# A change to a kernel

A Trainium2 kernel in raw Bass. Each change is traced through the code before it is run; then its result is given, and at the end why.

## The inputs

From the reference program:

~~~python
kernel_name = 'mk_gps_d1_gnn_r8_dd13a8'
~~~

The reference program's inputs, by name, type and shape:

~~~text
x: float32 [6250, 256]
src: int32 [100000]
dst: int32 [100000]
L0_gnn_W_in: float32 [256, 256]
L0_gnn_b_in: float32 [256]
L0_gnn_W_out: float32 [256, 256]
L0_gnn_b_out: float32 [256]
L0_gnn_W_ih: float32 [768, 512]
L0_gnn_b_ih: float32 [768]
L0_gnn_W_hh: float32 [768, 256]
L0_gnn_b_hh: float32 [768]
L0_mix_Wq: float32 [256, 256]
L0_mix_bq: float32 [256]
L0_mix_Wk: float32 [256, 256]
L0_mix_bk: float32 [256]
L0_mix_Wv: float32 [256, 256]
L0_mix_bv: float32 [256]
L0_mix_Wfc: float32 [256, 256]
L0_mix_bfc: float32 [256]
L0_ffn_Wg: float32 [256, 8]
L0_ffn_bg: float32 [8]
L0_ffn_W1: float32 [8, 256, 512]
L0_ffn_b1: float32 [8, 512]
L0_ffn_W2: float32 [8, 512, 256]
L0_ffn_b2: float32 [8, 256]
~~~

## The kernel

This version passes the check below. Parts that the changes do not touch are left out, as marked.

~~~python
import concourse.bass as bass
from concourse import mybir
from contextlib import ExitStack
F32 = mybir.dt.float32
F32R = mybir.dt.float32r
F16 = mybir.dt.float16
I32 = mybir.dt.int32
U32 = mybir.dt.uint32
U16 = mybir.dt.uint16
ALU = mybir.AluOpType
ACT = mybir.ActivationFunctionType
AX = mybir.AxisListType
P = 128
NODES = 6250
D = 256
NBLK = -(-NODES // P)
TAIL = NODES - (NBLK - 1) * P
EDGES = 100000
EP = 125
EC = EDGES // EP
HEADS = 8
DK = D // HEADS
NEXP = 8
HID = 512
EPS = 1e-5
UNIT = 2
RING = 4
def whole(n, m):
    return -(-n // m) * m
CHUNKS = 2
CC = EC // CHUNKS
ETILES = whole((EP * CC + NBLK * (P - 1)) // P, UNIT * RING)
ROUNDS = ETILES // (UNIT * RING)
# ... lines 34 to 39 stand in the diff
    def __init__(self, sem):
        self.sem, self.n = sem, 0
    def after(self, eng, ins):
        self.n += 1
        ins.then_inc(self.sem, 1)
        eng.wait_ge(self.sem, self.n)
def constants(nc, T, s):
    with nc.Block() as block:
        @block.gpsimd
        def _(pool):
# ... lines 50 to 61 left out
            c.after(pool, nc.gpsimd.iota(T.ramp_i[:, :], pattern=[[1, ETILES]], base=0,
# ... lines 63 to 65 left out
def rstd_steps(nc, dve, c, st, mean, rstd, tmp):
# ... lines 67 to 70 left out
    c.after(dve, nc.vector.tensor_tensor(rstd, ve, vo, ALU.add))
    c.after(dve, nc.vector.tensor_scalar(mean, mean, 0.5, None, ALU.mult))
    c.after(dve, nc.vector.tensor_tensor(tmp, tmp, tmp, ALU.mult))
    c.after(dve, nc.vector.tensor_scalar(rstd, rstd, 1.0 / D, EPS, ALU.mult, ALU.add))
    c.after(dve, nc.vector.scalar_tensor_tensor(out=rstd, in0=tmp, scalar=0.25, in1=rstd,
                                                op0=ALU.mult, op1=ALU.add))
class Gate:
    def __init__(self, passed):
        self.passed = passed
    def wait(self, eng, sem, value):
        eng.wait_ge(sem, value)
        eng.sem_inc(self.passed, 1)
def behind(b, n):
    return not isinstance(b, int) or b >= n
def pairs(n, eng, body, first=0):
    m = (n - first) // 2
    if m:
        with eng.Fori(0, m) as j:
            for k in range(2):
                body(j * 2 + (first + k), k)
    if (n - first) % 2:
        body(n - 1, 0)
def normalise(nc, A, T, s):
    ctx = ExitStack()
    with ctx:
        def sb(name, shape, dt=F32):
            return ctx.enter_context(nc.sbuf_tensor(name, shape, dt))
        X = sb("X", [P, NBLK, D])
# ... lines 99 to 112 stand in the diff
        def _(sp):
            for g in range(NBLK // NG):
                b0, n = g * NG, NG if g < NBLK // NG - 1 else NG - 1
                sp.dma_start(X[:, b0:b0 + n, :],
# ... lines 117 to 122 stand in the diff
            sp.dma_start(A.xs_dram.rearrange("(b p) f -> p b f", p=P), X[:, :, :]).then_inc(stored, 16)
            sp.wait_ge(stored, 32)
        @block.scalar
        def _(act):
            act.wait_ge(var_ok, 1)
            nc.scalar.activation(tmp[:, :], tmp[:, :], ACT.Sqrt).then_inc(sd_ok, 1)
# ... lines 129 to 137 stand in the diff
            nc.gpsimd.tensor_tensor(X[:, :, :], X[:, :, :], XN[:, :, :], ALU.add).then_inc(xs_ok, 1)
        @block.vector
        def _(dve):
            c = Count(chain)
            nc.vector.memset(X[:, NBLK - 1, :], 0.0).then_inc(tail_clear, 1)
            nc.vector.tensor_scalar(xhi[:, :, D:ACOLS], T.ones16[:, 0:4].rearrange("p (a b) -> p a b", a=2),
                                    1.0, None, ALU.mult).then_inc(gram_used, 2)
            for g in range(NBLK // NG):
# ... lines 146 to 148 left out
                with dve.Fori(g * NG, g * NG + NG) as b:
                    nc.vector.bn_stats(st[:, bass.ds(b, 1), :].rearrange("p o f -> p (o f)"),
                                       X[:, bass.ds(b, 1), :].rearrange("p o f -> p (o f)")).then_inc(stats, 1)
# ... lines 152 to 156 left out
            with dve.Fori(0, NBLK) as b:
                nc.vector.tensor_scalar(XN[:, bass.ds(b, 1), :], X[:, bass.ds(b, 1), :],
                                        mean[:, bass.ds(b, 1)], rstd[:, bass.ds(b, 1)],
                                        ALU.subtract, ALU.mult).then_inc(xn_ok, 1)
            def low(b, k):
                dve.wait_ge(hi_ok, b + 1)
                nc.vector.tensor_tensor(xlo[:, k, :], XN[:, bass.ds(b, 1), :].rearrange("p o f -> p (o f)"),
                                        xhi[:, k, 0:D].bitcast(F32), ALU.subtract).then_inc(lo_ok, 1)
            pairs(NBLK, dve, low)
# ... lines 166 to 168 left out
        def _(pe):
            for f in range(2):
                nc.tensor.matmul(pg[:, f, 0:ACOLS], T.zeros16[:, 0:P], T.zeros16[:, 0:ACOLS], start=True, stop=False)
            def gram(b, k):
                pe.wait_ge(lo_ok, b + 1)
                for f in range(2):
# ... lines 175 to 177 left out
                    last = nc.tensor.matmul(pg[:, f, 0:D], hi, xlo[:, k, :], start=False, stop=False)
                last.then_inc(gram_used, 1)
            pairs(NBLK, pe, gram)
            for f in range(2):
                last = nc.tensor.matmul(pg[:, f, 0:ACOLS], T.zeros16[:, 0:P], T.zeros16[:, 0:ACOLS], start=False, stop=True)
            last.then_inc(mm, 1)
def part(w, o, q, n=1):
    start, width, first = ((0, 2 * D, 0), (12 * D, D, 0), (16 * D, 2 * D, 4))[o]
    v = w[:, start + (q - first) * width:start + (q - first + n) * width]
    return v.rearrange("p (q c) -> p q c", q=n) if n > 1 else v
def weights(nc, A, T, W, s):
    ctx = ExitStack()
    with ctx:
        def sb(name, shape, dt=F32):
            return ctx.enter_context(nc.sbuf_tensor(name, shape, dt))
        G = T.gram
# ... lines 194 to 210 left out
        pw = ctx.enter_context(nc.psum_tensor("pw", [P, 4, 512], F32))
        NPIECE = 5
        PIECE = WCOLS // NPIECE
# ... lines 214 to 225 left out
        def _(act):
            def load(dst, src):
                act.dma_start(dst, src).then_inc(w_in, 16)
# ... lines 229 to 245 left out
            for q in range(NPIECE):
                cols = slice(q * PIECE, (q + 1) * PIECE)
                nc.scalar.activation(W.hi[:, cols], WF[:, cols], ACT.Copy).then_inc(split_hi, 1)
        @block.vector
        def _(dve):
# ... lines 251 to 256 left out
            def evict(after_mm, *copies):
                dve.wait_ge(mm, after_mm)
                for ins in copies:
                    last = ins()
                last.then_inc(ev, 1)
# ... lines 262 to 289 left out
            for q in range(NPIECE):
                dve.wait_ge(split_hi, q + 1)
                cols = slice(q * PIECE, (q + 1) * PIECE)
                nc.vector.tensor_tensor(W.lo[:, cols], WF[:, cols], W.hi[:, cols].bitcast(F32), ALU.subtract)
        @block.tensor
        def _(pe):
            def product(out_parts, lhs, rhs):
                for a, out in enumerate(out_parts):
                    for k, r in enumerate(rhs):
                        last = nc.tensor.matmul(out, lhs[k][a], r, start=k == 0, stop=k == len(rhs) - 1)
                last.then_inc(mm, 1)
# ... lines 301 to 304 left out
            for f in range(2):
                last = nc.tensor.matmul(pw[0:1, 0, f * P:(f + 1) * P], G[:, f, D:D + 1], T.ident[:, :], start=True, stop=True)
            last.then_inc(mm, 1)
# ... lines 308 to 326 left out
class Sort:
    def __init__(self, nc, ctx, s, name, parts, cols, bins, tiles, counted, merged, per, groups):
        def sb(n, shape, dt=F32):
            return ctx.enter_context(nc.sbuf_tensor(f"{name}_{n}", shape, dt))
        self.parts, self.cols, self.bins, self.tiles = parts, cols, bins, tiles
        self.n_count, self.n_merge, self.per, self.n_group = counted, merged, per, groups
        self.key = sb("key", [P, cols], F16)
# ... lines 334 to 340 stand in the diff
        self.rest16 = sb("rest16", [P, cols], F16)
        self.pos = sb("pos", [P, cols])
        self.part0 = sb("part0", [P, cols])
        self.part1 = sb("part1", [P, cols])
        self.low, self.col = self.colsum, self.before
        self.total_i = sb("total_i", [P, 1], I32)
        self.ntiles = sb("ntiles", [P, 1])
        self.ntiles16 = sb("ntiles16", [P, 1], F16)
        self.base = sb("base", [P, 1])
        self.end = sb("end", [P, 1])
        self.past = sb("past", [P, tiles], F16)
        self.to_slot = sb("to_slot", [P, 2, per, 2, P], F16)
        self.to_tile = sb("to_tile", [P, 2, per, tiles], F16)
        self.pa = ctx.enter_context(nc.psum_tensor(f"{name}_pa", [P, 512], F32))
        self.pt = ctx.enter_context(nc.psum_tensor(f"{name}_pt", [P, 512], F32))
        self.pp = [ctx.enter_context(nc.psum_tensor(f"{name}_pp{k}", [P, 512], F32)) for k in range(2)]
        self.masked, self.used, self.counted, self.tiled, self.based, self.split, self.placed, \
            self.merged, self.pasts, self.tabled, self.chain, self.cleared, self.hots, self.hot_used, self.done = (
                s(f"{name}_{n}") for n in ("masked", "used", "counted", "tiled", "based", "split",
                                           "placed", "merged", "pasts", "tabled", "chain", "cleared",
                                           "hots", "hot_used", "done"))
# ... lines 362 to 370 stand in the diff
        R = self.R
        n = R.parts
        return self.nc.vector.tensor_scalar(R.mask[0:n, k, :], R.key[0:n, :], self.T.ramp32[0:n, bass.ds(b, 1)],
                                            None, ALU.is_equal).then_inc(R.masked, 1)
    def count(self, ch, b, k):
        R = self.R
        self.dve.wait_ge(R.used, b + (ch * R.n_count + 1))
        self.mask(b, k)
    def bases(self, ch, table, table_base):
# ... lines 380 to 386 stand in the diff
        nc.vector.tensor_copy(R.ntiles16[:, :], R.ntiles[:, :]).then_inc(R.tiled, 1)
        c.after(dve, nc.vector.tensor_tensor(R.before[:, :], R.before[:, :], R.colsum[:, :], ALU.subtract))
        dve.wait_ge(R.based, ch + 1)
        c.after(dve, nc.vector.tensor_scalar(R.base[:, :], R.pa[:, 0:1], float(P), None, ALU.mult))
        c.after(dve, nc.vector.tensor_tensor(R.end[:, :], R.pa[:, 0:1], R.ntiles[:, :], ALU.add))
        nc.vector.tensor_scalar(R.past[:, :], T.ramp16[:, 0:R.tiles], R.end[:, 0:1], None, ALU.is_ge).then_inc(R.pasts, 1)
        c.after(dve, nc.vector.tensor_scalar(R.slot_i[:, :], R.before[:, :], R.base[:, 0:1], None, ALU.add))
        c.after(dve, nc.vector.tensor_scalar(R.tile_i[:, :], R.slot_i[:, :], 7, None, ALU.arith_shift_right))
        c.after(dve, nc.vector.tensor_scalar(R.slot_i[:, :], R.slot_i[:, :], P - 1, None, ALU.bitwise_and))
        c.after(dve, nc.vector.tensor_copy(R.tile16[:, :], R.tile_i[:, :]))
        nc.vector.tensor_copy(R.rest16[:, :], R.slot_i[:, :]).then_inc(R.split, 1)
        self.mask(0, 0)
        dve.wait_ge(R.tabled, ch + 1)
        c.after(dve, nc.vector.tensor_scalar(table, R.pt[0:1, 0:R.tiles], float(R.bins - 1), float(table_base), ALU.min, ALU.add))
    def merge(self, ch, b, k):
        R = self.R
        n, done = R.parts, ch * R.n_merge
        self.dve.wait_ge(R.merged, b + (done + 2))
        self.mask(b + 1, 1 - k)
        self.T.gate_dve.wait(self.dve, R.placed, b + (done + 1))
        self.nc.vector.copy_predicated(R.pos[0:n, :], R.mask[0:n, k, :].bitcast(U16),
                                       R.pp[k][0:n, 0:R.cols]).then_inc(R.merged, 1)
    def slots(self, ch):
        nc, dve, R, c = self.nc, self.dve, self.R, self.c
        dve.wait_ge(R.merged, (ch + 1) * R.n_merge + 2)
        c.after(dve, nc.vector.tensor_copy(R.slot_i[:, :], R.pos[:, :]))
        c.after(dve, nc.vector.tensor_scalar(R.tile_i[:, :], R.slot_i[:, :], P - 1, None, ALU.bitwise_and))
# ... lines 414 to 416 left out
    def spread(self, ch, g, col, n, k):
        nc, R, T = self.nc, self.R, self.T
        m = R.parts
        self.dve.wait_ge(R.hot_used, g + (ch * R.n_group + 1))
        for j in range(n):
            e = bass.ds(col + j, 1)
            for q, part_q in enumerate((R.part0, R.part1)):
                nc.vector.tensor_scalar(R.to_slot[0:m, k, j, q, :], T.ramp16[0:m, 0:P], R.low[0:m, e],
                                        part_q[0:m, e], ALU.is_equal, ALU.mult)
            last = nc.vector.tensor_scalar(R.to_tile[0:m, k, j, :], T.ramp16[0:m, 0:R.tiles], R.col[0:m, e],
                                           None, ALU.is_equal)
        last.then_inc(R.hots, 1)
class SortPE:
    def __init__(self, nc, pe, T, R):
        self.nc, self.pe, self.T, self.R = nc, pe, T, R
# ... lines 432 to 436 left out
    def count(self, ch, b, k):
        R, n = self.R, self.R.parts
        self.T.gate_pe.wait(self.pe, R.masked, b + (self.masks(ch) + 1))
        self.nc.tensor.matmul(R.pa[:, 0:R.cols], self.T.colsel[0:n, bass.ds(63 - b, P)],
                              R.mask[0:n, k, :], start=False, stop=False).then_inc(R.used, 1)
    def masks(self, ch):
        return ch * (self.R.n_count + 1 + self.R.n_merge)
    def bases(self, ch):
        nc, pe, R, T = self.nc, self.pe, self.R, self.T
        self.empty(R.pa[:, 0:R.cols], False).then_inc(R.counted, 1)
# ... lines 447 to 452 left out
    def merge(self, ch, b, k):
        nc, pe, R, T = self.nc, self.pe, self.R, self.T
        n = R.parts
        pe.wait_ge(R.masked, b + (self.masks(ch) + R.n_count + 1))
        pe.wait_ge(R.merged, b + (ch * R.n_merge + 1))
        out = R.pp[k][0:n, 0:R.cols]
        nc.tensor.matmul(out, T.ident128[:, bass.ds(b, 1)].to_broadcast([P, n]), R.tile16[:, :], start=True, stop=False)
        nc.tensor.matmul(out, T.ident1[:, bass.ds(b, 1)].to_broadcast([P, n]), R.rest16[:, :], start=False, stop=False)
        nc.tensor.matmul(out, T.upper[0:n, 0:n], R.mask[0:n, k, :], start=False, stop=True).then_inc(R.placed, 1)
    def open_spread(self, ch):
        R = self.R
        self.pe.wait_ge(R.merged, (ch + 1) * R.n_merge + 2)
        for q in range(2):
            self.empty(R.pp[q][:, 0:R.tiles], True)
    def spread(self, ch, g, n, k):
        R, m = self.R, self.R.parts
        self.pe.wait_ge(R.hots, g + (ch * R.n_group + 1))
        for j in range(n):
            for q in range(2):
                last = self.nc.tensor.matmul(R.pp[q][:, 0:R.tiles], R.to_slot[0:m, k, j, q, :],
                                             R.to_tile[0:m, k, j, :], start=False, stop=False)
        last.then_inc(R.hot_used, 1)
    def close_spread(self):
# ... lines 476 to 488 stand in the diff
        with eng.Fori(start, start + n) as i:
            for q in range(RING):
                u = i * RING + (q - start * RING)
                step(u, q)
                if unit:
# ... lines 494 to 511 stand in the diff
    with ctx:
        def sb(name, shape, dt=F32):
# ... lines 514 to 541 stand in the diff
                for q in range(RING):
                    n = i * RING + q
                    T.gate_pool.wait(pool, idx_ok, n + 1)
# ... lines 545 to 556 stand in the diff
                nc.scalar.copy(idx_st[:, q, :], src).then_inc(idx_ok, 1)
            def one_hot(ch, n, q):
                act.wait_ge(pe_done, n + (RING - 1))
                for g in range(UNIT):
                    t = n * UNIT + (g - ch * ETILES)
                    last = nc.scalar.activation(apart[:, q % 2, g, :], T.ramp32[:, :], ACT.Square,
                                                bias=minus[:, ch % 2, bass.ds(t, 1)])
                last.then_inc(apart_ok, 1)
                act.wait_ge(apart_ok, n + 1)
                nc.scalar.activation(hot[:, q % 2, :, :], apart[:, q % 2, :, :], ACT.Relu, bias=one[:, :],
                                     scale=-1.0).then_inc(hot_ok, 1)
            for ch in range(NCH):
                with act.Fori(ch * ROUNDS, (ch + 1) * ROUNDS - 1) as i:
                    for q in range(RING):
                        n = i * RING + q
                        one_hot(ch, n, q)
                        t = (n + RING) * UNIT - ch * ETILES
                        stage(i, q, other[:, ch % 2, bass.ds(t, UNIT)])
                i = (ch + 1) * ROUNDS - 1
                if ch + 1 < NCH:
                    act.wait_ge(decoded, ch + 2)
                for q in range(RING):
                    one_hot(ch, i * RING + q, q)
                    if ch + 1 < NCH:
                        stage(i, q, other[:, 1 - ch % 2, q * UNIT:(q + 1) * UNIT])
# ... lines 582 to 603 stand in the diff
                    c.after(dve, nc.vector.tensor_scalar(u, oth, (1 << LOW) - 1, None, ALU.bitwise_and))
                    c.after(dve, nc.vector.tensor_copy(R.part0[0:EP, :], u))
                    c.after(dve, nc.vector.tensor_scalar(u, tgt, P - 1, 2, ALU.bitwise_and, ALU.logical_shift_left))
# ... lines 607 to 612 stand in the diff
                @staticmethod
                def end(ch):
                    u, v = work[:, :], other[:, ch % 2, :]
                    dve.wait_ge(R.done, ch + 1)
                    if ch >= 2:
                        dve.wait_ge(idx_ok, (ch - 1) * UNITS + RING)
                        dve.wait_ge(hot_ok, (ch - 1) * UNITS)
                    c.after(dve, nc.vector.tensor_copy(u, R.pp[1][:, 0:ETILES]))
                    c.after(dve, nc.vector.tensor_scalar(v, u, 3, None, ALU.bitwise_and))
                    c.after(dve, nc.vector.scalar_tensor_tensor(
                        out=other[:, ch % 2, :], in0=v, scalar=float(1 << LOW), in1=R.pp[0][:, 0:ETILES],
                        op0=ALU.mult, op1=ALU.add))
                    c.after(dve, nc.vector.tensor_scalar(u, u, 2, None, ALU.arith_shift_right))
                    nc.vector.tensor_scalar(minus[:, ch % 2, :], u, -1.0, float(P), ALU.mult, ALU.add).then_inc(decoded, 1)
                    dve.wait_ge(decoded, ch + 1)
            def adder(ch):
                def add(n, q):
                    _, blks = nc.values_load_multi_w_load_instructions(
                        table[0:1, ch % 2, bass.ds(n * UNIT - ch * ETILES, UNIT)], engines=(mybir.EngineType.DVE,),
# ... lines 632 to 634 left out
                    for g in range(UNIT):
                        dve.wait_ge(added, n * UNIT + (g + 2 * UNIT))
                        a = acc[:, bass.ds(blks[g] * ACOLS, ACOLS)]
                        nc.vector.tensor_tensor(a, a, ps[:, q % 2, g, 0:ACOLS], ALU.add).then_inc(added, 1)
                return add
            beside(dve, 0, None, Steps, 0)
            for ch in range(NCH - 1):
                beside(dve, ch * ROUNDS, adder(ch), Steps, ch + 1)
            add = adder(NCH - 1)
            with dve.Fori((NCH - 1) * ROUNDS, NCH * ROUNDS) as i:
                for q in range(RING):
                    add(i * RING + q, q)
        @block.tensor
        def _(pe):
            sort = SortPE(nc, pe, T, R)
            class Steps:
                count, merge, bases = sort.count, sort.merge, sort.bases
# ... lines 652 to 656 left out
                def spread(ch, g, col, n, k):
                    sort.spread(ch, g, n, k)
                @staticmethod
                def end(ch):
                    sort.close_spread()
            def total(n, q):
                pe.wait_ge(hot_ok, n + 1)
# ... lines 664 to 671 stand in the diff
                beside(pe, ch * ROUNDS, total, Steps, ch + 1)
            with pe.Fori((NCH - 1) * ROUNDS, NCH * ROUNDS) as i:
                for q in range(RING):
                    total(i * RING + q, q)
def update(nc, A, T, W, acc, s):
    ctx = ExitStack()
    with ctx:
        def sb(name, shape, dt=F32):
            return ctx.enter_context(nc.sbuf_tensor(name, shape, dt))
# ... lines 681 to 692 left out
        pt = ctx.enter_context(nc.psum_tensor("upt", [P, 2, 512], F32))
# ... lines 694 to 696 left out
        chain, aux_ok, mean_ok, tr_ok, hi_ok, lo_ok, gates, sig_ok, pre_ok, tanh_ok, x1_ok = (
# ... lines 698 to 703 left out
        def _(sp):
            def load(b, k):
                sp.wait_ge(x1_ok, b + 1)
                for t, src in ((xn, A.xn_dram), (xs, A.xs_dram)):
                    sp.dma_start(t[:, k, :], src[bass.ds(b * P, P), :]).then_inc(rows_in[k], 16)
            pairs(NBLK, sp, load)
        @block.scalar
        def _(act):
            act.wait_ge(aux_ok, 1)
            def means(b, k):
                act.wait_ge(tr_ok, b + 1)
                for d in range(2):
                    last = nc.scalar.activation(ag[:, k, d, :], acc_v[:, d, bass.ds(b, 1), 0:D].rearrange("p o f -> p (o f)"),
                                                ACT.Copy, scale=rc[:, bass.ds(b + d * NBLK, 1)])
                last.then_inc(mean_ok, 1)
# ... lines 719 to 724 left out
            def gate(b, k):
# ... lines 726 to 730 left out
                act.dma_start(A.x1_dram[bass.ds(b * P, P), :], x1[:, k, :]).then_inc(x1_out[k], 16)
# ... lines 732 to 744 left out
        def _(dve):
# ... lines 746 to 754 left out
            for sem in (x1_ok, tr_ok, gates):
                dve.sem_inc(sem, 2)
            def low(b, k):
# ... lines 758 to 760 left out
                nc.vector.tensor_tensor(tlo[:, k, 4:6, :].rearrange("p a b -> p (a b)"), pt[:, 1, 0:2 * P],
                                        thi[:, k, 4:6, :].rearrange("p a b -> p (a b)").bitcast(F32),
                                        ALU.subtract).then_inc(lo_ok, 1)
            def stage(b, k):
                dve.wait_ge(tr_ok, b + 1)
                nc.vector.tensor_copy(aux_st[:, k, :], aux[:, bass.ds(b, 1), :].rearrange("p o f -> p (o f)")).then_inc(stg_ok, 1)
            def gru(b, k):
# ... lines 768 to 772 left out
                nc.vector.tensor_tensor(n, n, po[:, k, 1, 0:D], ALU.add).then_inc(pre_ok, 1)
# ... lines 774 to 779 left out
                nc.vector.tensor_tensor(n, n, xs[:, k, :], ALU.add).then_inc(dchain, 1)
# ... lines 781 to 783 left out
                nc.vector.tensor_tensor(y, n, po[:, k, 2, D:2 * D], ALU.add).then_inc(x1_ok, 1)
                dve.wait_ge(x1_ok, b + 3)
                nc.vector.tensor_copy(acc_v[:, 0, bass.ds(b, 1), 0:D].rearrange("p o f -> p (o f)"), y)
                nc.vector.bn_stats(st2[:, bass.ds(b, 1), :].rearrange("p o f -> p (o f)"), y).then_inc(st_ok, 1)
# ... lines 788 to 807 left out
        def _(pe):
            def transposes(b, k):
# ... lines 810 to 812 left out
                pe.wait_ge(lo_ok, b + 1)
                for q in range(6):
                    src = (ag[:, k, q // 2, :] if q < 4 else xn[:, k, :])[:, (q % 2) * P:(q % 2 + 1) * P]
                    nc.tensor.transpose(pt[:, q // 4, (q % 4) * P:(q % 4 + 1) * P], src, T.ident[:, :])
                nc.tensor.matmul(pt[0:6, 1, 2 * P:3 * P], aux_st[:, k, :], T.ident[:, :], start=True, stop=True).then_inc(tr_ok, 1)
            def products(b, k):
                pe.wait_ge(lo_ok, b + 2)
                pe.wait_ge(x1_ok, b + 1)
                for o, c0, c1, p0, p1 in ((0, 0, 2 * D, 0, 6), (1, 2 * D, 3 * D, 0, 4), (2, 3 * D, 5 * D, 4, 6)):
                    out = po[:, k, o, 0:c1 - c0]
                    nc.tensor.matmul(out, thi[0:6, k, 6, :], W.aux[:, c0:c1], start=True, stop=False)
                    for q in range(p0, p1):
                        nc.tensor.matmul(out, thi[:, k, q, :], part(W.hi, o, q), start=False, stop=False)
                        nc.tensor.matmul(out, thi[:, k, q, :], part(W.lo, o, q), start=False, stop=False)
                        last = nc.tensor.matmul(out, tlo[:, k, q, :], part(W.hi, o, q), start=False, stop=q == p1 - 1)
                last.then_inc(gates, 1)
# ... lines 829 to 837 left out
        def _(pool):
            pool.sem_inc(lo_ok, 1)
def route(nc, A, T, acc, s):
    ctx = ExitStack()
    with ctx:
        def sb(name, shape, dt=F32):
            return ctx.enter_context(nc.sbuf_tensor(name, shape, dt))
# ... lines 845 to 852 left out
        pt = ctx.enter_context(nc.psum_tensor("rpt", [P, 2, 512], F32))
        pg = ctx.enter_context(nc.psum_tensor("rpg", [P, 2, 512], F32))
# ... lines 855 to 861 left out
        def _(sp):
            sp.dma_start(wg[:, :, :], A.wg.rearrange("(c p) n -> p c n", p=P)).then_inc(w_in, 16)
            sp.dma_start(bg[:, :], A.bg.rearrange("(o n) -> o n", o=1)).then_inc(w_in, 16)
            def store(b, k):
                sp.wait_ge(x2_ok, b + 1)
                sp.dma_start(A.x2_dram[bass.ds(b * P, P), :], x2[:, k, :]).then_inc(x2_out[k], 16)
# ... lines 868 to 879 left out
        def _(dve):
            c = Count(chain)
            nc.vector.memset(one[:, :], 1.0).then_inc(one_ok, 1)
            dve.sem_inc(tr_ok, 2)
            dve.sem_inc(sc_ok, 2)
# ... lines 885 to 914 left out
        def _(pe):
            pe.wait_ge(w_in, 32)
            pe.wait_ge(one_ok, 1)
            def gate(b, k):
                pe.wait_ge(x2_ok, b + 1)
                for q in range(2):
                    last = nc.tensor.transpose(pt[:, k, q * P:(q + 1) * P], x2[:, k, q * P:(q + 1) * P], T.ident[:, :])
                last.then_inc(tr_ok, 1)
                pe.wait_ge(t_ok, b + 1)
                nc.tensor.matmul(pg[:, k, 0:NEXP], one[:, :], bg[:, :], start=True, stop=False)
                for q in range(2):
                    last = nc.tensor.matmul(pg[:, k, 0:NEXP], x2t[:, k, q, :], wg[:, q, :], start=False, stop=q == 1)
                last.then_inc(sc_ok, 1)
            pairs(NBLK, pe, gate)
def sort_tokens(nc, A, T, s):
    ctx = ExitStack()
    with ctx:
        def sb(name, shape, dt=F32):
# ... lines 933 to 939 stand in the diff
        tok_ok, chain = s("x_tok"), s("x_ch")
        @block.gpsimd
        def _(pool):
            nc.gpsimd.iota(token[:, :], pattern=[[0, 2], [P, NBLK]], base=0, channel_multiplier=1).then_inc(tok_ok, 1)
        @block.vector
        def _(dve):
            c = Count(chain)
            sort = SortDVE(nc, dve, T, R)
            nc.vector.memset(T.tokens[:, XTILES:], 0)
            c.after(dve, nc.vector.tensor_copy(R.key[:, :], T.expert[:, :]))
            pairs(NEXP, dve, lambda b, k: sort.count(0, b, k))
            dve.wait_ge(tok_ok, 1)
            c.after(dve, nc.vector.tensor_scalar(high[:, :], token[:, :], LOW, None, ALU.arith_shift_right))
            c.after(dve, nc.vector.tensor_copy(R.part1[:, :], high[:, :]))
            c.after(dve, nc.vector.tensor_scalar(token[:, :], token[:, :], (1 << LOW) - 1, None, ALU.bitwise_and))
            c.after(dve, nc.vector.tensor_copy(R.part0[:, :], token[:, :]))
            sort.bases(0, T.xtable[0:1, 0:XTILES], 0)
            pairs(NEXP, dve, lambda b, k: sort.merge(0, b, k))
            sort.slots(0)
# ... lines 959 to 967 stand in the diff
            sort = SortPE(nc, pe, T, R)
            sort.open_count()
            pairs(NEXP, pe, lambda b, k: sort.count(0, b, k))
            sort.bases(0)
            pairs(NEXP, pe, lambda b, k: sort.merge(0, b, k))
            sort.open_spread(0)
            pairs(R.n_group, pe, lambda g, k: sort.spread(0, g, PERX, k))
            sort.close_spread()
def experts(nc, A, T, s):
    ctx = ExitStack()
    with ctx:
        def sb(name, shape, dt=F32):
            return ctx.enter_context(nc.sbuf_tensor(name, shape, dt))
        KD, KH = D // P, HID // P
# ... lines 982 to 991 left out
        rows = sb("xrows", [P, RING, D])
        idx_st = sb("xidx", [P, RING], I32)
# ... lines 994 to 997 left out
        px = ctx.enter_context(nc.psum_tensor("epx", [P, 2, 512], F32))
        ph = ctx.enter_context(nc.psum_tensor("eph", [P, 2, 512], F32))
        pg = ctx.enter_context(nc.psum_tensor("epg", [P, 2, 512], F32))
        py = ctx.enter_context(nc.psum_tensor("epy", [P, 2, 512], F32))
# ... lines 1002 to 1005 left out
        idx_ok, tx, xhi, xlo, h_ok, g_ok, tg, hhi, hlo, y_mm = (
# ... lines 1007 to 1010 left out
        ROUNDS = XTILES // RING
# ... lines 1012 to 1026 left out
        def _(sp):
            for n in range(NWT):
# ... lines 1029 to 1031 left out
                src = (A.w2 if second else A.w1)[e, :, :].rearrange("(c p) n -> p c n", p=P)
                sp.dma_start(raw[:, n % 2, :].rearrange("p (c n) -> p c n", c=KH if second else KD), src).then_inc(raw_in[n % 2], 16)
# ... lines 1034 to 1043 left out
            def store(t, k):
                sp.wait_ge(y_ok, t + 3)
                sp.dma_start(A.y_dram[bass.ds(t * P, P), :], y[:, k, :]).then_inc(y_out[k], 16)
            pairs(XTILES, sp, store)
            for k in range(2):
                sp.wait_ge(y_out[k], 16 * (XTILES // 2))
        @block.gpsimd
        def _(pool):
            with pool.Fori(0, ROUNDS) as i:
                for q in range(RING):
# ... lines 1054 to 1056 left out
                    nc.gpsimd.indirect_dma_start(
                        out=rows[:, q, :], out_offset=None, in_=A.x2_dram[:, :],
                        in_offset=bass.IndirectOffsetOnAxis(ap=idx_st[:, q:q + 1], axis=0)).then_inc(got[q], 16)
        @block.scalar
        def _(act):
# ... lines 1062 to 1067 left out
            def split_x(t, q):
                act.wait_ge(tx, t + (RING + 1))
                act.wait_ge(h_ok, t + 1)
                nc.scalar.activation(xt[0][:, q % 2, :], px[:, q % 2, 0:KD * P], ACT.Copy).then_inc(xhi, 1)
                nc.scalar.copy(idx_st[:, q:q + 1], T.tokens[:, bass.ds(t + RING, 1)]).then_inc(idx_ok, 1)
# ... lines 1073 to 1082 left out
        def _(dve):
            nc.vector.tensor_scalar(twos[:, :], T.ident[0:2, :], 0.0, 1.0, ALU.mult, ALU.add).then_inc(w_ok, 1)
            dve.sem_inc(tx, RING)
            for sem in (h_ok, tg, y_mm, xlo, g_ok, hlo, y_ok):
                dve.sem_inc(sem, 2)
            for n in range(NWT):
                e, second = divmod(n, 2)
                w = w2 if second else w1
                cols = slice(e * KD * HID, (e + 1) * KD * HID)
# ... lines 1092 to 1101 left out
            def low_x(t, q):
                dve.wait_ge(xhi, t + 1)
                nc.vector.tensor_tensor(xt[1][:, q % 2, :], px[:, q % 2, 0:KD * P],
                                        xt[0][:, q % 2, :].bitcast(F32), ALU.subtract).then_inc(xlo, 1)
# ... lines 1106 to 1116 left out
        def _(pe):
# ... lines 1118 to 1126 left out
            def turn_x(t, q):
                pe.wait_ge(got[q], got_value(t, q))
                pe.wait_ge(xlo, t + 1)
                for c in range(KD):
                    last = nc.tensor.transpose(px[:, q % 2, c * P:(c + 1) * P], rows[:, q, c * P:(c + 1) * P], T.ident[:, :])
                last.then_inc(tx, 1)
            def got_value(t, q):
                return (t - q) * (16 // RING) + 16
            def hidden(t, q):
                e = load_expert(t)
                pe.wait_ge(xlo, t + 3)
# ... lines 1138 to 1140 left out
                for c in range(KD):
# ... lines 1142 to 1145 left out
                    last = nc.tensor.matmul(out, x_l, w_h, start=False, stop=c == KD - 1)
                last.then_inc(h_ok, 1)
            def turn_h(t, q):
                pe.wait_ge(g_ok, t + 3)
                pe.wait_ge(hlo, t + 1)
                for c in range(KH):
                    last = nc.tensor.transpose(pg[:, q % 2, c * P:(c + 1) * P], act_h[:, q % 2, c * P:(c + 1) * P], T.ident[:, :])
                last.then_inc(tg, 1)
            def outputs(t, q):
# ... lines 1155 to 1159 left out
                for c in range(KH):
# ... lines 1161 to 1164 left out
                    last = nc.tensor.matmul(out, h_l, w_h, start=False, stop=c == KH - 1)
                last.then_inc(y_mm, 1)
            skewed(pe, (turn_x, 0), (hidden, 0), (turn_h, 1), (outputs, 2))
def combine(nc, A, T, s):
    ctx = ExitStack()
    with ctx:
        def sb(name, shape, dt=F32):
            return ctx.enter_context(nc.sbuf_tensor(name, shape, dt))
# ... lines 1173 to 1188 left out
        def _(pool):
            for i in range(rounds):
# ... lines 1191 to 1193 left out
                for j in range(2):
                    for q in range(NG):
                        nc.gpsimd.indirect_dma_start(
                            out=yy[:, j, q, :], out_offset=None, in_=A.y_dram[:, :],
                            in_offset=bass.IndirectOffsetOnAxis(ap=idx_st[:, j, q:q + 1], axis=0)).then_inc(got, 16)
        @block.vector
        def _(dve):
            for i in range(rounds):
                dve.wait_ge(got, (i + 1) * 2 * NG * 16)
                dve.wait_ge(x_in, 16 * (i + 1))
                nc.vector.tensor_tensor(x1[:, :, :], x1[:, :, :], yy[:, 0, :, :], ALU.add).then_inc(sum_ok, 1)
                dve.wait_ge(sum_ok, i + 1)
                nc.vector.tensor_tensor(x1[:, :, :], x1[:, :, :], yy[:, 1, :, :], ALU.add).then_inc(done, 1)
        @block.sync
        def _(sp):
            n_out = 0
            for i in range(rounds):
                if i:
                    sp.wait_ge(out_ok, 16 * n_out)
                r = slice(i * NG * P, (i + 1) * NG * P)
# ... lines 1214 to 1223 left out
def gps_layer(nc, args):
    ctx = ExitStack()
    with ctx:
        A, T, W = Names(), Names(), Names()
        (A.x, A.src, A.dst, A.w_in, A.b_in, A.w_out, A.b_out, A.wih_t, A.b_ih, A.whh_t, A.b_hh) = (
            args[n] for n in "x src dst w_in b_in w_out b_out wih_t b_ih whh_t b_hh".split())
        (A.wq, A.bq, A.wk_t, A.bk, A.wv_t, A.bv, A.wfc_t, A.bfc, A.wg, A.bg, A.w1, A.b1, A.w2, A.b2, A.out) = (
            args[n] for n in "wq bq wk_t bk wv_t bv wfc_t bfc wg bg w1 b1 w2 b2 out".split())
        def sb(name, shape, dt=F32):
            return ctx.enter_context(nc.sbuf_tensor(name, shape, dt))
        def s(name):
            return ctx.enter_context(nc.semaphore(name))
        NP = NBLK * P
# ... lines 1237 to 1242 stand in the diff
        T.ident128 = sb("ident128", [P, P], F16)
        T.upper = sb("upper", [P, P], F16)
        T.colsel = sb("colsel", [P, 192], F16)
        T.ones16 = sb("ones16", [P, 16], F16)
        T.zeros16 = sb("zeros16", [P, 512], F16)
        T.ramp16 = sb("ramp16", [P, ETILES], F16)
# ... lines 1249 to 1251 left out
        T.slot_of = sb("slot_of", [P, 2 * NBLK], I32)
        T.tokens = sb("tokens", [P, XTILES + RING], I32)
        T.xtable = sb("xtable", [1, XTILES], I32)
        with ExitStack() as blocks:
            def sb2(name, shape, dt=F32):
                return blocks.enter_context(nc.sbuf_tensor(name, shape, dt))
# ... lines 1258 to 1260 left out
            with ExitStack() as first:
                T.ramp_i = first.enter_context(nc.sbuf_tensor("ramp_i", [P, ETILES], I32))
                T.gram = first.enter_context(nc.sbuf_tensor("gram", [P, 3, D + 1], F32))
# ... lines 1264 to 1266 left out
            with ExitStack() as edges:
                def sb3(name, shape, dt=F32):
                    return edges.enter_context(nc.sbuf_tensor(name, shape, dt))
                acc = sb3("acc", [P, 2 * NBLK * ACOLS])
# ... lines 1271 to 1301 left out
~~~

## The check

Each version is built for the chip and then run in the instruction-level simulator with its race detector on. The run must end, and the outputs must be finite and agree with the reference within bounds. A version can fail by a data race, a semaphore race, a deadlock, NaN or inf, wrong values, a read of memory that it has not written, or a refusal by the build. The simulator fills memory that was never written with NaN and refuses most reads of bytes that still belong to an earlier tile. The race detector takes semaphore waits and drains, with what follows from them, as order. Queue order serves between TensorE's matmuls and transposes, except in the row-tile case below; on another engine it does not order a compute instruction's write after an earlier compute instruction's read, whatever the distance. It also counts as data races, when nothing orders them, two engines on one PSUM bank and 32-partition quadrant, reads included; two matmuls from different row tiles of one tiling mode into one bank and quadrant; and two Pool instructions in which different Q7 cores both read or both write the same 16 partitions, the cores being counted from each operand's start partition. A wait on an engine's compute instruction covers its earlier compute instructions. Most reads of SBUF or PSUM bytes last written under another tensor's name are refused, padding included.

## Change 1, to the kernel above

~~~diff
--- before.py
+++ after.py
@@ -34,6 +34,7 @@
 XTILES = whole((2 * NBLK * P + NEXP * (P - 1)) // P, RING)
 LOW = 11
 ACOLS = D + 2
+SPLIT = ACOLS + D
 WCOLS = 20 * D
 GCOLS = 5 * D
 class Count:
@@ -99,14 +100,15 @@
         XN = sb("XN", [P, NBLK, D])
         st = sb("st", [P, NBLK, 6])
         mean, rstd, tmp = sb("mean", [P, NBLK]), sb("rstd", [P, NBLK]), sb("tmp", [P, NBLK])
-        xhi = sb("xhi", [P, 2, ACOLS], F32R)
-        xlo = sb("xlo", [P, 2, D], F32R)
+        both = sb("both", [P, 2, SPLIT], F32R)
+        xhi, xlo = both[:, :, 0:ACOLS], both[:, :, ACOLS:]
         pg = ctx.enter_context(nc.psum_tensor("pg", [P, 2, 512], F32))
         block = ctx.enter_context(nc.Block())
         NG = 7
         x_in = [s(f"x_in{g}") for g in range(NBLK // NG)]
         tail_clear, tail_in, stats, var_ok, sd_ok, xn_ok, xs_ok = (
             s(n) for n in ("tail_clear", "tail_in", "stats", "var_ok", "sd_ok", "xn_ok", "xs_ok"))
+        both_out = [s(f"both_out{k}") for k in range(2)]
         stored, hi_ok, lo_ok, gram_used, chain, mm = (
             s(n) for n in ("stored", "hi_ok", "lo_ok", "gram_used", "n_chain", "gram_ok"))
         @block.sync
@@ -117,6 +119,12 @@
                              A.x[b0 * P:(b0 + n) * P, :].rearrange("(b p) f -> p b f", p=P)).then_inc(x_in[g], 16)
             sp.wait_ge(tail_clear, 1)
             sp.dma_start(X[0:TAIL, NBLK - 1, :], A.x[(NBLK - 1) * P:NODES, :]).then_inc(tail_in, 16)
+            def store(b, k):
+                sp.wait_ge(lo_ok, b + 1)
+                sp.dma_start(A.split_dram[bass.ds(b * P, P), :], both[:, k, :].bitcast(F32)).then_inc(both_out[k], 16)
+            pairs(NBLK, sp, store)
+            sp.wait_ge(both_out[0], 16 * (NBLK - NBLK // 2))
+            sp.wait_ge(both_out[1], 16 * (NBLK // 2))
             sp.wait_ge(xn_ok, NBLK)
             sp.dma_start(A.xn_dram.rearrange("(b p) f -> p b f", p=P), XN[:, :, :]).then_inc(stored, 16)
             sp.wait_ge(xs_ok, 1)
@@ -129,9 +137,13 @@
             def high(b, k):
                 act.wait_ge(xn_ok, b + 1)
                 act.wait_ge(gram_used, b + 1)
+                if behind(b, 2):
+                    act.wait_ge(both_out[k], (b - k) * 8)
                 nc.scalar.activation(xhi[:, k, 0:D], XN[:, bass.ds(b, 1), :].rearrange("p o f -> p (o f)"),
                                      ACT.Copy).then_inc(hi_ok, 1)
-            pairs(NBLK, act, high)
+            high(0, 0)
+            high(1, 1)
+            pairs(NBLK, act, high, first=2)
         @block.gpsimd
         def _(pool):
             pool.wait_ge(xn_ok, NBLK)
@@ -334,7 +346,6 @@
         self.mask = sb("mask", [P, 2, cols], F16)
         self.colsum = sb("colsum", [P, cols])
         self.before = sb("before", [P, cols])
-        self.zero = sb("zero", [P, cols])
         self.slot_i = sb("slot_i", [P, cols], I32)
         self.tile_i = sb("tile_i", [P, cols], I32)
         self.tile16 = sb("tile16", [P, cols], F16)
@@ -362,9 +373,8 @@
 class SortDVE:
     def __init__(self, nc, dve, T, R):
         self.nc, self.dve, self.T, self.R, self.c = nc, dve, T, R, Count(R.chain)
-        nc.vector.memset(R.zero[:, :], 0.0).then_inc(R.cleared, 1)
         nc.vector.memset(R.pos[:, :], 0.0).then_inc(R.cleared, 1)
-        dve.wait_ge(R.cleared, 2)
+        dve.wait_ge(R.cleared, 1)
         for sem in (R.used, R.merged, R.hot_used):
             dve.sem_inc(sem, 2)
     def mask(self, b, k):
@@ -380,7 +390,9 @@
         nc, dve, R, T, c = self.nc, self.dve, self.R, self.T, self.c
         dve.wait_ge(R.counted, ch + 1)
         c.after(dve, nc.vector.tensor_copy(R.colsum[:, :], R.pa[:, 0:R.cols]))
-        c.after(dve, nc.vector.tensor_tensor_scan(R.before[:, :], R.colsum[:, :], R.zero[:, :], 0.0, ALU.add, ALU.add))
+        zero = R.slot_i[:, :].bitcast(F32)
+        c.after(dve, nc.vector.memset(zero, 0.0))
+        c.after(dve, nc.vector.tensor_tensor_scan(R.before[:, :], R.colsum[:, :], zero, 0.0, ALU.add, ALU.add))
         c.after(dve, nc.vector.tensor_scalar(R.total_i[:, :], R.before[:, R.cols - 1:R.cols], float(P - 1), None, ALU.add))
         c.after(dve, nc.vector.tensor_scalar(R.total_i[:, :], R.total_i[:, :], 7, None, ALU.arith_shift_right))
         c.after(dve, nc.vector.tensor_copy(R.ntiles[:, :], R.total_i[:, :]))
@@ -476,13 +488,14 @@
         for q in range(2):
             last = self.empty(self.R.pp[q][:, 0:self.R.tiles], False)
         last.then_inc(self.R.done, 1)
-PER = 3
-COUNT_ROUNDS = -(-NBLK // (2 * RING))
-MERGE_ROUNDS = -(-NBLK // RING)
+BINS_COUNTED = 7
+BINS_MERGED = 5
+PER = 2
+COUNT_ROUNDS = -(-NBLK // (BINS_COUNTED * RING))
+MERGE_ROUNDS = -(-NBLK // (BINS_MERGED * RING))
 SPREAD_ROUNDS = CC // (PER * RING)
-REST_ROUNDS = -(-(CC - SPREAD_ROUNDS * PER * RING) // RING)
-SORT_ROUNDS = COUNT_ROUNDS + MERGE_ROUNDS + SPREAD_ROUNDS + REST_ROUNDS
-assert CC == SPREAD_ROUNDS * PER * RING + REST_ROUNDS * RING and SORT_ROUNDS < ROUNDS
+SORT_ROUNDS = COUNT_ROUNDS + MERGE_ROUNDS + SPREAD_ROUNDS
+assert CC == SPREAD_ROUNDS * PER * RING and SORT_ROUNDS <= ROUNDS
 def beside(eng, first, unit, steps, ch):
     def loop(a, n, step):
         start = first + a
@@ -494,18 +507,19 @@
                     unit(i * RING + q, q)
         return a + n
     def count(u, q):
-        for k in range(2):
-            steps.count(ch, u * 2 + k, k)
+        for j in range(BINS_COUNTED):
+            steps.count(ch, u * BINS_COUNTED + j, (q * BINS_COUNTED + j) % 2)
+    def merge(u, q):
+        for j in range(BINS_MERGED):
+            steps.merge(ch, u * BINS_MERGED + j, (q * BINS_MERGED + j) % 2)
     steps.begin(ch)
     a = loop(0, COUNT_ROUNDS, count)
     steps.bases(ch)
-    a = loop(a, MERGE_ROUNDS, lambda u, q: steps.merge(ch, u, q % 2))
+    a = loop(a, MERGE_ROUNDS, merge)
     steps.slots(ch)
     a = loop(a, SPREAD_ROUNDS, lambda u, q: steps.spread(ch, u, u * PER, PER, q % 2))
-    g, col = SPREAD_ROUNDS * RING, SPREAD_ROUNDS * RING * PER
-    a = loop(a, REST_ROUNDS, lambda u, q: steps.spread(ch, u + g, u + col, 1, q % 2))
     steps.end(ch)
-    if unit:
+    if unit and a < ROUNDS:
         loop(a, ROUNDS - a, lambda u, q: None)
 def aggregate(nc, A, T, acc, s):
     ctx = ExitStack()
@@ -514,28 +528,33 @@
             return ctx.enter_context(nc.sbuf_tensor(name, shape, dt))
         NCH = 2 * CHUNKS
         UNITS = ROUNDS * RING
-        ends = [sb(f"ends{d}", [P, EC], I32) for d in range(2)]
-        R = Sort(nc, ctx, s, "e", EP, CC, NBLK, ETILES, 2 * RING * COUNT_ROUNDS, RING * MERGE_ROUNDS, PER,
-                 RING * (SPREAD_ROUNDS + REST_ROUNDS))
+        ends = [sb(f"ends{d}", [P, CC], I32) for d in range(2)]
+        R = Sort(nc, ctx, s, "e", EP, CC, NBLK, ETILES, BINS_COUNTED * RING * COUNT_ROUNDS,
+                 BINS_MERGED * RING * MERGE_ROUNDS, PER, RING * SPREAD_ROUNDS)
         table = sb("table", [1, 2, ETILES], I32)
         other = sb("other", [P, 2, ETILES], I32)
         minus = sb("minus", [P, 2, ETILES])
-        rows = sb("rows", [P, RING, UNIT, ACOLS])
+        rows = sb("rows", [P, RING, UNIT, SPLIT], F32R)
         idx_st = sb("idx_st", [P, RING, UNIT], I32)
         apart = sb("apart", [P, 2, UNIT, P])
-        hot = sb("hot", [P, 2, UNIT, P])
+        hot = sb("hot", [P, 2, UNIT, P], F32R)
         one = sb("g_one", [P, 1])
         work = sb("work", [P, ETILES], I32)
         ps = ctx.enter_context(nc.psum_tensor("gps", [P, 2, UNIT, 512], F32))
         block = ctx.enter_context(nc.Block())
+        keyed = s("g_keyed")
         ends_in, decoded, idx_ok, apart_ok, hot_ok, pe_done, added, cleared, chain = (
             s(f"g_{n}") for n in ("ends", "decoded", "idx", "apart", "hot", "pe", "added", "cleared", "chain"))
         got = [s(f"g_got{q}") for q in range(RING)]
         @block.sync
         def _(sp):
-            for d, a in enumerate((A.dst, A.src)):
-                sp.dma_start(ends[d][0:EP, :], a.rearrange("(p c) -> p c", p=EP)).then_inc(ends_in, 16)
-            sp.wait_ge(ends_in, 32)
+            for ch in range(NCH):
+                if ch:
+                    sp.wait_ge(keyed, ch)
+                cols = slice((ch % CHUNKS) * CC, (ch % CHUNKS + 1) * CC)
+                for t, a in zip(ends, (A.dst, A.src) if ch < CHUNKS else (A.src, A.dst)):
+                    sp.dma_start(t[0:EP, :], a.rearrange("(p c) -> p c", p=EP)[:, cols]).then_inc(ends_in, 16)
+            sp.wait_ge(ends_in, 32 * NCH)
         @block.gpsimd
         def _(pool):
             with pool.Fori(0, NCH * ROUNDS) as i:
@@ -545,12 +564,12 @@
                     T.gate_pool.wait(pool, pe_done, n + 1)
                     for g in range(UNIT):
                         nc.gpsimd.indirect_dma_start(
-                            out=rows[:, q, g, 0:D], out_offset=None, in_=A.xn_dram[:, :],
+                            out=rows[:, q, g, :].bitcast(F32), out_offset=None, in_=A.split_dram[:, :],
                             in_offset=bass.IndirectOffsetOnAxis(ap=idx_st[:, q, g:g + 1], axis=0)).then_inc(got[q], 16)
         @block.scalar
         def _(act):
             act.wait_ge(decoded, 1)
-            act.wait_ge(cleared, 4)
+            act.wait_ge(cleared, 3)
             nc.scalar.copy(idx_st[:, :, :], other[:, 0, 0:RING * UNIT].rearrange("p (a b) -> p a b", a=RING)).then_inc(idx_ok, RING)
             def stage(i, q, src):
                 act.wait_ge(got[q], i * (UNIT * 16) + UNIT * 16)
@@ -582,22 +601,20 @@
         @block.vector
         def _(dve):
             c = Count(chain)
-            nc.vector.memset(rows[:, :, :, D:ACOLS], 1.0).then_inc(cleared, 1)
             nc.vector.memset(one[:, :], 1.0).then_inc(cleared, 1)
             half = NBLK * ACOLS
             nc.vector.memset(acc[:, 0:half], 0.0).then_inc(cleared, 1)
             nc.vector.memset(acc[:, half:], 0.0).then_inc(cleared, 1)
             sort = SortDVE(nc, dve, T, R)
-            dve.wait_ge(cleared, 4)
+            dve.wait_ge(cleared, 3)
             dve.sem_inc(pe_done, RING)
             dve.sem_inc(added, 2 * UNIT)
-            dve.wait_ge(ends_in, 32)
             class Steps:
                 count, merge, slots, spread = sort.count, sort.merge, sort.slots, sort.spread
                 @staticmethod
                 def begin(ch):
-                    d, cols = ch // CHUNKS, slice((ch % CHUNKS) * CC, (ch % CHUNKS + 1) * CC)
-                    tgt, oth = ends[d][0:EP, cols], ends[1 - d][0:EP, cols]
+                    dve.wait_ge(ends_in, 32 * (ch + 1))
+                    tgt, oth = ends[0][0:EP, :], ends[1][0:EP, :]
                     u, v = R.slot_i[0:EP, :], R.tile_i[0:EP, :]
                     c.after(dve, nc.vector.tensor_scalar(u, tgt, 7, None, ALU.arith_shift_right))
                     c.after(dve, nc.vector.tensor_copy(R.key[0:EP, :], u))
@@ -607,6 +624,7 @@
                     c.after(dve, nc.vector.tensor_scalar(v, oth, LOW, None, ALU.arith_shift_right))
                     c.after(dve, nc.vector.tensor_tensor(u, u, v, ALU.bitwise_or))
                     c.after(dve, nc.vector.tensor_scalar(R.part1[0:EP, :], u, 4.0 * P, None, ALU.add))
+                    dve.sem_inc(keyed, 1)
                 @staticmethod
                 def bases(ch):
                     sort.bases(ch, table[0:1, ch % 2, :], (ch // CHUNKS) * NBLK)
@@ -664,8 +682,9 @@
                 pe.wait_ge(got[q], n * (UNIT * 16 // RING) + (RING - q) * (UNIT * 16 // RING))
                 pe.wait_ge(added, n * UNIT + UNIT)
                 for g in range(UNIT):
-                    last = nc.tensor.matmul(ps[:, q % 2, g, 0:ACOLS], hot[:, q % 2, g, :], rows[:, q, g, :],
-                                            start=True, stop=True)
+                    w = hot[:, q % 2, g, :]
+                    nc.tensor.matmul(ps[:, q % 2, g, 0:ACOLS], w, rows[:, q, g, 0:ACOLS], start=True, stop=False)
+                    last = nc.tensor.matmul(ps[:, q % 2, g, 0:D], w, rows[:, q, g, ACOLS:], start=False, stop=True)
                 last.then_inc(pe_done, 1)
             beside(pe, 0, None, Steps, 0)
             for ch in range(NCH - 1):
@@ -933,7 +952,7 @@
             return ctx.enter_context(nc.sbuf_tensor(name, shape, dt))
         token = sb("token", [P, 2 * NBLK], I32)
         high = sb("high", [P, 2 * NBLK], I32)
-        both = sb("both", [P, XTILES])
+        low_part = sb("low_part", [P, XTILES])
         PERX = 7
         R = Sort(nc, ctx, s, "x", P, 2 * NBLK, NEXP, XTILES, NEXP, NEXP, PERX, 2 * NBLK // PERX)
         block = ctx.enter_context(nc.Block())
@@ -959,9 +978,9 @@
             c.after(dve, nc.vector.tensor_copy(T.slot_of[:, :], R.slot_i[:, :]))
             pairs(R.n_group, dve, lambda g, k: sort.spread(0, g, g * PERX, PERX, k))
             dve.wait_ge(R.done, 1)
-            c.after(dve, nc.vector.tensor_copy(both[:, :], R.pp[0][:, 0:XTILES]))
+            c.after(dve, nc.vector.tensor_copy(low_part[:, :], R.pp[0][:, 0:XTILES]))
             c.after(dve, nc.vector.scalar_tensor_tensor(out=T.tokens[:, 0:XTILES], in0=R.pp[1][:, 0:XTILES],
-                                                        scalar=float(1 << LOW), in1=both[:, :],
+                                                        scalar=float(1 << LOW), in1=low_part[:, :],
                                                         op0=ALU.mult, op1=ALU.add))
         @block.tensor
         def _(pe):
@@ -1237,6 +1256,7 @@
         T.gate_dve, T.gate_pe, T.gate_pool = (Gate(s(f"passed_{n}")) for n in ("dve", "pe", "pool"))
         A.xn_dram, A.xs_dram, A.x1_dram, A.x2_dram = (
             nc.dram_tensor(f"{n}_rows", [NP, D], F32).ap() for n in ("xn", "xs", "x1", "x2"))
+        A.split_dram = nc.dram_tensor("split_rows", [NP, SPLIT], F32).ap()
         A.y_dram = nc.dram_tensor("y_rows", [XTILES * P, D], F32).ap()
         T.ident = sb("ident", [P, P])
         T.ident1 = sb("ident1", [P, P], F16)
~~~

### Trace

1. The diff in order.
   - `SPLIT = 514`.
   - normalise: `xhi`/`xlo` become views of `both` [P,2,514]; new semaphores `both_out[0..1]`; an SP `store` loop into `A.split_dram`; an ACT wait in `high`, with trips 0 and 1 peeled.
   - Sort: `zero` is dropped, `cleared` goes 2→1, and the scan's zero operand becomes `R.slot_i` bitcast to F32.
   - beside: 7 counts and 5 merges per step, PER=2, no rest loop, `SORT_ROUNDS <= ROUNDS`, tail loop guarded.
   - aggregate: `ends` shrinks to [P,CC] and is reloaded per chunk under `keyed`; `rows` and `hot` become F32R; the gather reads `split_dram`; `cleared` goes 4→3; `total` issues two matmuls.
   - sort_tokens: `both` is renamed `low_part`.
   - gps_layer: `A.split_dram` is declared.

2. Constants. NBLK = 49, CC = 400. ETILES = whole((50000 + 49·127)//128, 8) = whole(439, 8) = 440, so ROUNDS = 55 and UNITS = 220. COUNT_ROUNDS = ceil(49/28) = 2, MERGE_ROUNDS = ceil(49/20) = 3, SPREAD_ROUNDS = 400//8 = 50. SORT_ROUNDS = 55. Both asserts hold (400 = 50·8, 55 <= 55). The old sum was 7 + 13 + 33 + 1 = 54, with `SORT_ROUNDS < ROUNDS`. The strict sign has gone, so the round left over after `end` has gone too.

3. Does the store race with the reuse of `both`? `store(b,k)` waits `lo_ok >= b+1`; `lo_ok` comes from DVE after the ones columns, also written by DVE. `high(2,0)` waits `both_out[0] >= 16`, `high(3,1)` waits `both_out[1] >= 16`, and the last, `high(48,0)`, waits 48·8 = 384 = 24 stores (b = 0, 2, .., 46). `low` writes `xlo[k]` only after `hi_ok >= b+1`, hence after that wait. The final waits are 25·16 and 24·16, and `pairs` gives exactly 25 and 24 stores. One store per semaphore is in flight, so the shared-semaphore hazard the Trainium skill's DMA page describes does not arise. Closed.

4. The scan's zero. `memset(zero)` and the scan each pass through `c.after`, and `slot_i` is not rewritten until `before` has been produced. In `begin`, `slot_i` is last used to form `part1`, ahead of `bases`. `cleared` now has one increment and its wait is 1. Closed.

5. Bin indices and parity. Count index u·7+j reaches 55, so `colsel` starts at 63−55 = 8. Merge reaches 59 and masks bin 60. Bins above 48 match nothing. Four steps carry 28 or 20 bins, both even, so (q·7+j)%2 equals the parity of b, and likewise for 5. n_count = 56 and n_merge = 60 are passed to Sort, so the offsets `ch * R.n_count` agree. For spread, u·2 reaches 398+1 = 399, and n_group = 200. Closed.

6. `ends` reload. SP waits `keyed >= ch`; DVE raises it after the chained reads have completed. `begin(ch)` waits `32*(ch+1)`, and no later load can be in flight then. For ch >= 2 the order swaps to (src, dst), matching the old `ends[d]`. Closed.

7. `rows`, `hot` and `total`. The gather now fills all 514 columns, ones included, so the removed memset is replaced by data. The first matmul starts columns 0:258, the second adds into 0:256 in the same bank. SBUF growth in aggregate: rows +8192, ends −3200, zero −1600, to_slot −1024, to_tile −1760, net +608 bytes. No fault in the printed lines.

8. Where does `end` now stand against the units? In `beside` each trip does `step(u, q)` and then `unit(i * RING + q, q)`. For `beside(pe, 0, total, Steps, 1)` the rounds are count 0..1, merge 2..4, spread 5..54. Only then comes `steps.end(ch)`, and `a = 55` skips the tail loop. So PE must issue `total(216)` .. `total(219)` before `close_spread`, which raises `R.done`. Formerly `end` came after round 53 and round 54's units followed it.

9. Can ACT supply those units? Its `one_hot` and `stage` loops are unchanged. For ch = 0 the `Fori` covers rounds 0..53, making `hot_ok` 216 in all. Next it runs `i = 54` and `act.wait_ge(decoded, ch + 2)`, that is decoded >= 2, before any `one_hot(ch, i * RING + q, q)` of the last round. `hot_ok` is raised only by `one_hot`; the DVE prologue increments `pe_done` and `added` and leaves `hot_ok` alone.

10. Who raises `decoded` to 2? Only DVE's `end(1)`, which starts with `dve.wait_ge(R.done, ch + 1)`, R.done >= 2. `R.done` = 1 after chunk 0's sort; the second increment is PE's `close_spread` for chunk 1, issued after `total(219)`. PE stands at `total(216)`: `pe.wait_ge(hot_ok, n + 1)` needs 217 and 216 is the most available.

11. Could something break the ring? PE holds for hot_ok 217; ACT holds for decoded 2; DVE's `end(1)` holds for R.done 2; `R.done` lies behind PE's wait in PE's own program. No other engine increments any of the three. The first pass, `beside(pe, 0, None, Steps, 0)`, has no units and so gets through, giving decoded = 1. The later chunks are never reached. The left-out opening of DVE's `add` does not matter, since PE, ACT and `end` already close the ring.

12. Weighing. Steps 3 to 7 give no earlier failure in printed lines. The ring in steps 8 to 11 is certain on every schedule, at the last round of chunk 0 while chunk 1 is sorted: using all 55 rounds for the sort removes the spare round on which ACT's early wait for the next decode depended. The forecast is a deadlock.

Verdict before the run: it deadlocks (chance of passing: 3 in 100).

### Result

The version deadlocked.

~~~text
DeadlockException: Deadlock detected!
simulate(): machine quiescent with 5 timeline(s) still parked — deadlock:
  Core 0: DVE waits for PE, PE waits for ACT, ACT waits for DVE.
  The program has branches, so an instruction said to be still to come may never run.
  Core 0: DVE is stuck at I-3137 (RegisterAlu, just before kernel.py:656): g_pe (Sem154) is 220 and must be >= 221. PE I-7774 (Matmult, kernel.py:687) adds 1 on each pass of its loop, and PE is stuck in that loop at I-13741; 31 more instructions would add to it.
  Core 0: PE is stuck at I-13741 (FusedRegOps, just before kernel.py:686): g_hot (Sem153) is 216 and must be >= 217. ACT I-904 (Activation, kernel.py:585) would add 1, but comes 3 instructions after I-900, where ACT is stuck; 27 more instructions would add to it.
  Core 0: ACT is stuck at I-900 (EventSemaphore, just before kernel.py:581): g_decoded (Sem150) is 1 and must be >= 2. DVE I-3380 (TensorScalarPtr, kernel.py:644) would add 1, but comes 78 instructions after I-3137, where DVE is stuck; 2 more instructions would add to it.
  Core 0: SP is stuck at I-705 (DMACopy, kernel.py:556): g_keyed (Sem148) is 2 and must be >= 3. DVE I-3399 (EventSemaphore, just after kernel.py:626) would add 1, but comes 88 instructions after I-3137, where DVE is stuck; 1 more instruction would add to it.
  Core 0: PL is stuck at I-720 (EventSemaphore, just before kernel.py:566): g_idx (Sem151) is 220 and must be >= 221. ACT I-906 (TensorCopy, kernel.py:576) would add 1, but comes 4 instructions after I-900, where ACT is stuck; 23 more instructions would add to it.
~~~

## Trying a fix

Steps 8 to 11 found this ring. PE lacks `g_hot` 217, ACT lacks `g_decoded` 2, and DVE, parked on `g_pe` 221, cannot reach `end(1)`. A repair must restore one unit round after `end`; `BINS_MERGED = 7` makes 2 + 2 + 50 = 54 rounds.

~~~diff
--- before.py
+++ after.py
@@ -490,5 +490,5 @@
         last.then_inc(self.R.done, 1)
 BINS_COUNTED = 7
-BINS_MERGED = 5
+BINS_MERGED = 7
 PER = 2
 COUNT_ROUNDS = -(-NBLK // (BINS_COUNTED * RING))
@@ -496,5 +496,5 @@
 SPREAD_ROUNDS = CC // (PER * RING)
 SORT_ROUNDS = COUNT_ROUNDS + MERGE_ROUNDS + SPREAD_ROUNDS
-assert CC == SPREAD_ROUNDS * PER * RING and SORT_ROUNDS <= ROUNDS
+assert CC == SPREAD_ROUNDS * PER * RING and SORT_ROUNDS < ROUNDS
 def beside(eng, first, unit, steps, ch):
     def loop(a, n, step):
~~~

With 54 sort rounds, `close_spread` follows `total(215)`, which needs only the 216 counts of `hot_ok` that ACT supplies before its wait. The last round then runs in the tail loop. `n_merge` becomes 56, still even, so mask parity holds, and the highest masked bin falls from 60 to 56. No buffer grows. The risks are registers for 28 unrolled merges in one loop body, and a fault in chunks 1 to 3 that the deadlock hid; both look small. Chance of passing: 86 in 100.

The patched version passed the check.

The run confirms that 54 sort rounds let the program end with accepted outputs; it was not run on a chip. The patch cures the fault and adds no wait. It gives up the change's five merges per step. "A repair must restore one unit round" is too strong: ACT's `act.wait_ge(decoded, ch + 2)` could instead come after all four of the last round's `one_hot` calls, with its `stage` calls moved to a second loop behind the wait (untried). The `assert` edit only guards the build.

## Why change 1 failed

The rule comes from the code's waits: an engine must not wait for a result while it still owes the work that others must finish before producing that result. Before the change, `SORT_ROUNDS < ROUNDS` kept a round of units behind `end`, so ACT could stop there safely. A chip would hang too (not run): the Trainium skill's hang page names unsatisfiable semaphore waits as a cause.

The trace in hindsight. Steps 8 to 10 decided it.

Step 11 is false where it says "DVE's `end(1)` holds for R.done 2". DVE had not reached `end(1)`; it was parked in a unit before it. Step 11 set the left-out opening of `add` aside; that wait likely stands there. The ring closes either way, since DVE's own units also precede `end`.

The deadlock did not settle the later parts of steps 3 to 7. The patched version keeps those lines, apart from the merge's bins per step in step 5, and passed the check with them.

To carry over. When a change re-packs interleaved work so that it fills every round of a loop, check whether another engine waits, before the last round, for what is produced only after that work. Here one spare round was a condition for progress.
